# Macaron layer: routed expert feed-forward around biased multi-head attention, with residuals

A Trainium2 kernel in raw Bass, and a series of changes to it. Each change is traced through the code, then its result is given.

`route` sorts 16384 token-expert pairs into 160 blocks of 128 by one-hot comparisons and matmuls, and layer-normalises the 32 row tiles, with GPSIMD computing the inverse deviations. `moe` runs over the blocks with expert weights staged in four `wraw` places, split into high and low halves by the scalar and vector engines, and gathers and scatters rows by indirect DMA. `attend` computes attention per batch with products split in the same way. `final` adds the four weighted expert rows of each token to the residual in a ring of `xt` and `y4` places, even places on the vector engine and odd ones on the scalar engine and GPSIMD. Inside a block, ordering between engines, and between dependent instructions of one engine, is by explicit semaphore counts, apart from matmuls that accumulate in program order.

## The inputs

The reference program's inputs, by name, type and shape:

~~~text
L0_attn_x: float32 [8, 512, 512]
L0_attn_Wqkv: float32 [1536, 512]
L0_attn_b_qkv: float32 [1536]
L0_attn_Wout: float32 [512, 512]
L0_attn_b_out: float32 [512]
L0_ffn_gate_weight: float32 [32, 256, 512]
L0_ffn_up_weight: float32 [32, 256, 512]
L0_ffn_down_weight: float32 [32, 512, 256]
L0_ffn_topk_idx: int32 [4096, 4]
L0_ffn_topk_weight: float32 [4096, 4]
~~~

## The kernel

This version passes the check below. Parts that the changes do not touch are left out, as marked.

~~~python
from contextlib import ExitStack
import concourse.bass as bass
from concourse import mybir
P = 128
ALU = mybir.AluOpType
ACT = mybir.ActivationFunctionType
AX = mybir.AxisListType
F32 = mybir.dt.float32
F32R = mybir.dt.float32r
BF16 = mybir.dt.bfloat16
I32 = mybir.dt.int32
T, D, E, K, I = 4096, 512, 32, 4, 256
B, S, H, HD = 8, 512, 16, 32
NP = T * K
J = NP // P
NB = NP // P + E
NT = T // P
DC = D // P
IC = I // P
WROW = DC * 2 * I + IC * D
GU = DC * 2 * I
NS = 4
SLOT0 = 4
EPS = 1e-5
NEG = -1e30
FAR = 1 << 20
KROWS = 3 * HD + 4
C_ID, C_MQ, C_MK, C_TRI, C_ROW, C_COL, C_ONE = 0, P, 2 * P, 3 * P, 4 * P, 4 * P + 256, 4 * P + 257
C_END = C_ONE + P
def ds(start, size):
    return bass.ds(start, size)
def raw(ap):
    return ap.bitcast(F32)
class Chain:
    def __init__(self, eng, sem, base=0, per=0, turn=0):
        self.eng, self.sem, self.at, self.n = eng, sem, base + turn * per, 0
    def step(self, instruction):
        instruction.then_inc(self.sem, 1)
        self.n += 1
        self.eng.wait_ge(self.sem, self.at + self.n)
def below(b, n):
    return isinstance(b, int) and b < n
def moments(v, spare, st, k):
    v.sem_inc(spare, 1)
    return v.bn_aggr(st[:, k, 6:8], st[:, k, 0:6])
def inverse_deviation(g, spare, done, turn, st, rstd):
    g.sem_inc(spare, 1)
    g.tensor_scalar(rstd[:, 0, :], st[:, :, 7], EPS, None, ALU.add).then_inc(done, 1)
    g.wait_ge(done, turn * 2 + 1)
    g.tensor_tensor(rstd[:, 0, :], rstd[:, 0, :], rstd[:, 1, :], ALU.pow).then_inc(done, 1)
def route(nc, tb, const_d, idx_d, x_d, xn_d):
    with ExitStack() as c:
        sb = lambda name, shape, dt=F32: c.enter_context(nc.sbuf_tensor(f"r_{name}", shape, dt))
        sem = lambda name: c.enter_context(nc.semaphore(f"r_{name}"))
        CH = 8
        NCH = J // CH
        assert NCH == NT // 2
        idx, idxf = sb("idx", [P, J], I32), sb("idxf", [P, J])
        onehot, cum = sb("onehot", [P, E, J]), sb("cum", [P, E, J])
        cnt = sb("cnt", [P, E])
        small = sb("small", [P, 6, E])
        prev, ends, nblk, first, last, off = (small[:, n, :] for n in range(6))
        nblk_i = sb("nblk_i", [P, E], I32)
        pos, posi, posf = sb("pos", [P, J]), sb("posi", [P, 2, J], I32), sb("posf", [P, 2, J])
        eqp = sb("eqp", [P, 2, CH, P], BF16)
        eqc = sb("eqc", [P, 2, CH, NB], BF16)
# ... lines 67 to 72 left out
        ps_cnt = c.enter_context(nc.psum_tensor("r_ps_cnt", [P, 2, E], F32))
        ps_pair = c.enter_context(nc.psum_tensor("r_ps_pair", [P, 2, NB], F32))
# ... lines 75 to 80 left out
        cst = tb["cst"]
        def row(n):
            return cst[:, C_ROW:C_ROW + n]
        with nc.Block() as block:
            @block.sync
            def _(sp):
                sp.dma_start(cst[:, :], const_d).then_inc(s_in, 16)
                sp.dma_start(idx[:, :], idx_d).then_inc(s_in, 16)
                for k in range(4):
                    sp.dma_start(xt[:, k, :], x_d[k * P:(k + 1) * P, :]).then_inc(s_x[k], 16)
                with sp.Fori(0, NT // 4 - 1) as i:
                    for k in range(4):
                        sp.wait_ge(s_ln, i * 4 + (k + 1))
                        sp.dma_start(xn_d[ds((i * 4 + k) * P, P), :], xo[:, k, :]).then_inc(s_o[k], 16)
                        sp.dma_start(xt[:, k, :], x_d[ds((i * 4 + 4 + k) * P, P), :]).then_inc(s_x[k], 16)
                for k in range(4):
                    t = NT - 4 + k
                    sp.wait_ge(s_ln, t + 1)
                    sp.dma_start(xn_d[t * P:(t + 1) * P, :], xo[:, k, :]).then_inc(s_o[k], 16)
                for k in range(4):
                    sp.wait_ge(s_o[k], 16 * (NT // 4))
            @block.vector
            def _(v):
# ... lines 104 to 126 left out
                ch.step(v.tensor_tensor(cum[:, :, :], cum[:, :, :], off.unsqueeze(2).to_broadcast([P, E, J]),
                                        ALU.add))
                ch.step(v.tensor_tensor(cum[:, :, :], cum[:, :, :], onehot[:, :, :], ALU.mult))
                ch.step(v.tensor_reduce(pos[:, :], cum[:, :, :].rearrange("p e j -> p j e"), AX.X, ALU.add))
                ch.step(v.tensor_copy(posi[:, 0, :], pos[:, :]))
                ch.step(v.tensor_scalar(posi[:, 1, :], posi[:, 0, :], 7, None, ALU.arith_shift_right))
                ch.step(v.tensor_scalar(posi[:, 0, :], posi[:, 0, :], P - 1, None, ALU.bitwise_and))
                v.tensor_copy(posf[:, :, :], posi[:, :, :]).then_inc(s_pos, 1)
                v.wait_ge(s_pos, 1)
                def chunk(q, h):
                    v.wait_ge(s_mm, q + 1)
                    v.tensor_tensor(eqp[:, h, :, :],
                                    posf[:, 0, ds(q * CH, CH)].unsqueeze(2).to_broadcast([P, CH, P]),
                                    row(P).unsqueeze(1).to_broadcast([P, CH, P]), ALU.is_equal)
                    v.tensor_tensor(eqc[:, h, :, :],
                                    posf[:, 1, ds(q * CH, CH)].unsqueeze(2).to_broadcast([P, CH, NB]),
                                    row(NB).unsqueeze(1).to_broadcast([P, CH, NB]),
                                    ALU.is_equal).then_inc(s_eq, 1)
                with v.Fori(0, NT // 4) as i:
                    chunk(i * 2, 0)
                    for k in range(4):
                        v.wait_ge(s_x[k], i * 16 + 16)
                        mom = v.bn_stats(st[:, k, 0:6], xt[:, k, :])
                    mom.then_inc(s_stat, 1)
                    v.wait_ge(s_stat, i + 1)
                    for k in range(4):
                        mom = moments(v, s_spare, st, k)
                    mom.then_inc(s_mom, 1)
                    chunk(i * 2 + 1, 1)
                    v.wait_ge(s_rstd, i * 2 + 2)
                    for k in range(4):
                        v.wait_ge(s_o[k], i * 16)
                        v.tensor_scalar(xo[:, k, :], xt[:, k, :], st[:, k, 6:7], rstd[:, 0, k:k + 1],
                                        ALU.subtract, ALU.mult).then_inc(s_ln, 1)
                v.wait_ge(s_mm, NCH + 2)
                ch.step(v.tensor_scalar(pair[:, 0, :], ps_pair[:, 1, :], float(J), -1.0, ALU.mult, ALU.add))
                ch.step(v.tensor_scalar(pair[:, 1, :], ps_pair[:, 0, :], 0.0, float(FAR), ALU.is_equal, ALU.mult))
                ch.step(v.tensor_tensor(pair[:, 0, :], pair[:, 0, :], ps_pair[:, 0, :], ALU.add))
# ... lines 165 to 186 left out
            def _(a):
                with a.Fori(0, NCH // 2) as i:
                    for h in range(2):
                        q = i * 2 + h
                        a.wait_ge(s_eq, q + 1)
                        a.activation(val[:, h, :, 1, :], eqc[:, h, :, :], ACT.Identity,
                                     scale=cst[:, C_COL:C_COL + 1]).then_inc(s_valp, 1)
            @block.gpsimd
            def _(g):
                with g.Fori(0, NCH // 2) as i:
                    for h in range(2):
                        q = i * 2 + h
                        if h:
                            g.wait_ge(s_mom, i + 1)
                            inverse_deviation(g, s_spare_g, s_rstd, i, st, rstd)
                        g.wait_ge(s_eq, q + 1)
                        g.tensor_tensor(val[:, h, :, 0, :], eqc[:, h, :, :],
                                        cst[:, ds(q * CH + (C_ROW + 1), CH)].unsqueeze(2).to_broadcast([P, CH, NB]),
                                        ALU.mult).then_inc(s_valc, 1)
            @block.tensor
            def _(pe):
                pe.sem_inc(s_mm, 2)
                pe.wait_ge(s_cnt, 1)
                pe.matmul(ps_cnt[:, 0, :], cst[:, C_TRI:C_TRI + P], cnt[:, :], start=True, stop=True)
                pe.matmul(ps_cnt[:, 1, :], cst[:, C_ONE:C_ONE + P], cnt[:, :], start=True,
                          stop=True).then_inc(s_pre, 1)
                def place(q, h, first, last):
                    pe.wait_ge(s_valp, q + 1)
                    pe.wait_ge(s_valc, q + 1)
                    for j in range(CH):
                        mm = pe.matmul(ps_pair[:, :, :].rearrange("p a n -> p (a n)"), eqp[:, h, j, :],
                                       val[:, h, j, :, :].rearrange("p a n -> p (a n)"),
                                       start=(first and j == 0), stop=(last and j == CH - 1),
                                       skip_group_check=True)
                    mm.then_inc(s_mm, 1)
                place(0, 0, True, False)
                place(1, 1, False, False)
                with pe.Fori(1, NCH // 2 - 1) as i:
                    for h in range(2):
                        place(i * 2 + h, h, False, False)
                place(NCH - 2, 0, False, False)
                place(NCH - 1, 1, False, True)
def moe(nc, tb, name, w_d, xn_d, y_d):
    with ExitStack() as c:
        sb = lambda n, shape, dt=F32: c.enter_context(nc.sbuf_tensor(f"{name}_{n}", shape, dt))
        ps = lambda n: c.enter_context(nc.psum_tensor(f"{name}_{n}", [P, 2, 512], F32))
        sem = lambda n: c.enter_context(nc.semaphore(f"{name}_{n}"))
        wraw = [sb(f"wraw{r}", [P, WROW]) for r in range(NS)]
        wh, wl = sb("wh", [P, SLOT0 + NS * WROW], F32R), sb("wl", [P, SLOT0 + NS * WROW], F32R)
        it, ip = sb("it", [P, 2], I32), sb("ip", [P, 2], I32)
        xg = sb("xg", [P, 2, D])
        xh, xl = sb("xh", [P, 2, DC, P], F32R), sb("xl", [P, 2, DC, P], F32R)
        sg, hm = sb("sg", [P, 2, I]), sb("hm", [P, 2, I])
        hh, hl = sb("hh", [P, 2, IC, P], F32R), sb("hl", [P, 2, IC, P], F32R)
        ob = sb("ob", [P, 2, D])
        idle = sb("idle", [1, 2 + 2 * NS])
        psx, psg, psh, pso = ps("psx"), ps("psg"), ps("psh"), ps("pso")
        s_raw = [sem(f"raw{r}") for r in range(NS)]
        s_gat = [sem(f"gat{j}") for j in range(2)]
        s_sca = [sem(f"sca{j}") for j in range(2)]
        s_wh, s_wl = [sem("wh0"), sem("wh1")], sem("wl")
        s_zero, s_it, s_ip, s_spare = sem("zero"), sem("it"), sem("ip"), sem("spare")
        s_spare_a, s_spare_v = sem("spare_a"), sem("spare_v")
        s_xt, s_xh, s_xl = sem("xt"), sem("xh"), sem("xl")
        s_gu, s_sg, s_hm = sem("gu"), sem("sg"), sem("hm")
# ... lines 252 to 256 left out
        TOP = SLOT0 + (NS - 1) * WROW
        HALF = WROW // 2
        def entry(eng, which, b):
            return eng.value_load(blk[0:1, which, ds(b, 1)], min_val=0, max_val=(E - 1, TOP)[which])
        def blocks(eng, turn):
            for b in range(NS):
                turn(b, b)
            with eng.Fori(1, NB // NS - 1) as i:
                for r in range(NS):
                    turn(i * NS + r, r)
            for b in range(NB - NS, NB):
                turn(b, b % NS)
        there = lambda b: not isinstance(b, int) or b < NB
        with nc.Block() as block:
            @block.sync
            def _(sp):
                def load(b, r):
                    if not below(b, NS):
                        sp.wait_ge(s_wl, b - (NS - 1))
                    new, e = entry(sp, 1, b), entry(sp, 0, b)
                    with sp.If(new > 0):
                        sp.dma_start(wraw[r][:, :], w_d[ds(e * P, P), :]).then_inc(s_raw[r], 16)
                    with sp.Else():
                        sp.sem_inc(s_raw[r], 16)
                    sp.nop()
                blocks(sp, load)
            @block.gpsimd
            def _(g):
                def gather(b, j):
                    if not below(b, 2):
                        g.wait_ge(s_xt, b - 1)
                    g.tensor_copy(it[:, j:j + 1], tb["tok"][:, ds(b, 1)]).then_inc(s_it, 1)
                    g.wait_ge(s_it, b + 1)
                    g.sem_inc(s_spare, 1)
                    g.indirect_dma_start(xg[:, j, :], None, xn_d, bass.IndirectOffsetOnAxis(it[:, j:j + 1], 0),
                                         bounds_check=tok_max, oob_is_err=False).then_inc(s_gat[j], 16)
                def scatter(b, j):
                    g.wait_ge(s_ob, b + 1)
                    g.tensor_copy(ip[:, j:j + 1], tb["pair"][:, ds(b, 1)]).then_inc(s_ip, 1)
                    g.wait_ge(s_ip, b + 1)
                    g.sem_inc(s_spare, 1)
                    g.indirect_dma_start(y_d, bass.IndirectOffsetOnAxis(ip[:, j:j + 1], 0), ob[:, j, :], None,
                                         bounds_check=pair_max, oob_is_err=False).then_inc(s_sca[j], 16)
                tok_max, pair_max = g.alloc_register(f"{name}_tok_max"), g.alloc_register(f"{name}_pair_max")
                g.reg_mov(tok_max, T - 1)
                g.reg_mov(pair_max, NP - 1)
                g.memset(idle[:, 0:1], 0.0)
                g.memset(xg[:, :, :], 0.0).then_inc(s_zero, 1)
                g.wait_ge(s_zero, 1)
                for b in range(4):
                    gather(b, b % 2)
                with g.Fori(2, NB // 2) as i:
                    for j in range(2):
                        gather(i * 2 + j, j)
                        scatter(i * 2 + (j - 4), j)
                for b in range(NB - 4, NB):
                    scatter(b, b % 2)
                for j in range(2):
                    g.wait_ge(s_sca[j], 16 * (NB // 2))
            @block.tensor
            def _(pe):
                def turn_x(b, j):
                    pe.wait_ge(s_gat[j], rounds(b, j) + 16)
                    if not below(b, 2):
                        pe.wait_ge(s_xl, b - 1)
                    for k in range(DC):
                        mm = pe.transpose(psx[:, j, k * P:(k + 1) * P], xg[:, j, k * P:(k + 1) * P], ident)
                    mm.then_inc(s_xt, 1)
                def gate_up(b, j):
                    at = pe.snap(slot[j], min_val=0, max_val=TOP)
                    pe.wait_ge(s_wl, b + 1)
                    pe.wait_ge(s_xl, b + 1)
                    if not below(b, 2):
                        pe.wait_ge(s_hm, b - 1)
                    for k in range(DC):
                        cols = ds(at + k * 2 * I, 2 * I)
                        for n, (x, w) in enumerate(((xh, wh), (xh, wl), (xl, wh))):
                            mm = pe.matmul(psg[:, j, :], x[:, j, k, :], w[:, cols],
                                           start=(k == 0 and n == 0), stop=(k == DC - 1 and n == 2))
                    mm.then_inc(s_gu, 1)
                def down(b, j):
                    at = pe.snap(slot[j], min_val=0, max_val=TOP)
                    pe.wait_ge(s_hl, b + 1)
                    if not below(b, 2):
                        pe.wait_ge(s_ob, b - 1)
                    for k in range(IC):
                        cols = ds(at + (GU + k * D), D)
                        for n, (h, w) in enumerate(((hh, wh), (hh, wl), (hl, wh))):
                            mm = pe.matmul(pso[:, j, :], h[:, j, k, :], w[:, cols],
                                           start=(k == 0 and n == 0), stop=(k == IC - 1 and n == 2))
                    mm.then_inc(s_dn, 1)
                def turn_h(b, j):
                    pe.wait_ge(s_hm, b + 1)
                    if not below(b, 2):
                        pe.wait_ge(s_hl, b - 1)
                    for k in range(IC):
                        mm = pe.transpose(psh[:, j, k * P:(k + 1) * P], hm[:, j, k * P:(k + 1) * P], ident)
                    mm.then_inc(s_ht, 1)
                slot = [pe.alloc_register(f"{name}_slot{j}") for j in range(2)]
                def find_slot(b, j):
                    pe.reg_load(slot[j], blk[0:1, 2, ds(b, 1)])
                def turn(b, r):
                    j = r % 2
                    gate_up(b, j)
                    if there(b + 1):
                        turn_x(b + 1, 1 - j)
                    if not below(b, 1):
                        down(b - 1, 1 - j)
                    if there(b + 1):
                        find_slot(b + 1, 1 - j)
                    turn_h(b, j)
                turn_x(0, 0)
                find_slot(0, 0)
                blocks(pe, turn)
                down(NB - 1, 1)
            @block.scalar
            def _(a):
# ... lines 374 to 376 left out
                def weights_high(b, r, half):
                    at = a.snap(new[r], min_val=0, max_val=TOP)
                    if half == 0:
                        a.wait_ge(s_raw[r], (b - r) * (16 // NS) + 16)
                        a.sem_inc(s_spare_a, 1)
                        if not below(b, NS):
                            a.wait_ge(s_dn, b - (NS - 1))
                            a.sem_inc(s_spare_a, 1)
                    with a.If(at > 0):
                        a.activation(wh[:, ds(at + half * HALF, HALF)], wraw[r][:, half * HALF:(half + 1) * HALF],
                                     ACT.Copy).then_inc(s_wh[half], 1)
                    with a.Else():
                        a.activation(idle[:, ds(2 + half * NS + r, 1)], idle[:, 0:1], ACT.Copy).then_inc(s_wh[half], 1)
                    a.nop()
                def rows_high(b, j):
                    a.wait_ge(s_xt, b + 1)
                    if not below(b, 2):
                        a.wait_ge(s_gu, b - 1)
                    a.activation(xh[:, j, :, :], psx[:, j, :].rearrange("p (k n) -> p k n", k=DC),
                                 ACT.Copy).then_inc(s_xh, 1)
                def silu(b, j):
                    a.wait_ge(s_gu, b + 1)
# ... lines 399 to 401 left out
                def result(b, j):
                    a.wait_ge(s_dn, b + 1)
                    if not below(b, 2):
                        a.wait_ge(s_sca[j], rounds(b, j))
                    a.activation(ob[:, j, :], pso[:, j, :], ACT.Copy).then_inc(s_ob, 1)
                def product_high(b, j):
                    a.wait_ge(s_ht, b + 1)
                    if not below(b, 2):
                        a.wait_ge(s_dn, b - 1)
                    a.activation(hh[:, j, :, :], psh[:, j, 0:I].rearrange("p (k n) -> p k n", k=IC),
                                 ACT.Copy).then_inc(s_hh, 1)
                def turn(b, r):
                    j = r % 2
                    if there(b + 3):
                        find_new(b + 3, (r + 3) % NS)
                    silu(b, j)
                    if there(b + 1):
                        rows_high(b + 1, 1 - j)
                    if not below(b, 1):
                        result(b - 1, 1 - j)
                    product_high(b, j)
                    if there(b + 3):
                        weights_high(b + 3, (r + 3) % NS, 0)
                    if there(b + 2):
                        weights_high(b + 2, (r + 2) % NS, 1)
# ... lines 427 to 436 left out
            def _(v):
                new = [v.alloc_register(f"{name}_new_v{r}") for r in range(NS)]
                def find_new(b, r):
                    v.reg_load(new[r], blk[0:1, 1, ds(b, 1)])
                def weights_low(b, r, half):
                    at = v.snap(new[r], min_val=0, max_val=TOP)
                    v.wait_ge(s_wh[half], b + 1)
                    v.sem_inc(s_spare_v, 1)
                    with v.If(at > 0):
                        cols = ds(at + half * HALF, HALF)
                        ins = v.tensor_tensor(wl[:, cols], wraw[r][:, half * HALF:(half + 1) * HALF],
                                              wh[:, cols].bitcast(F32), ALU.subtract)
                        if half:
                            ins.then_inc(s_wl, 1)
                    with v.Else():
                        if half:
                            v.memset(idle[:, 1:2], 0.0).then_inc(s_wl, 1)
                        else:
                            v.nop()
                    v.nop()
                def rows_low(b, j):
                    v.wait_ge(s_xh, b + 1)
                    v.tensor_tensor(xl[:, j, :, :], psx[:, j, :].rearrange("p (k n) -> p k n", k=DC),
                                    xh[:, j, :, :].bitcast(F32), ALU.subtract).then_inc(s_xl, 1)
                def product(b, j):
                    v.wait_ge(s_sg, b + 1)
                    if not below(b, 2):
                        v.wait_ge(s_ht, b - 1)
                    v.tensor_tensor(hm[:, j, :], sg[:, j, :], psg[:, j, I:2 * I], ALU.mult).then_inc(s_hm, 1)
                def product_low(b, j):
                    v.wait_ge(s_hh, b + 1)
                    v.tensor_tensor(hl[:, j, :, :], psh[:, j, 0:I].rearrange("p (k n) -> p k n", k=IC),
                                    hh[:, j, :, :].bitcast(F32), ALU.subtract).then_inc(s_hl, 1)
                def turn(b, r):
                    j = r % 2
                    if there(b + 3):
                        find_new(b + 3, (r + 3) % NS)
                    product(b, j)
                    if there(b + 1):
                        rows_low(b + 1, 1 - j)
                    product_low(b, j)
                    if there(b + 3):
                        weights_low(b + 3, (r + 3) % NS, 0)
                    if there(b + 2):
                        weights_low(b + 2, (r + 2) % NS, 1)
                for b in range(3):
                    find_new(b, b)
                    for half in range(2 if b < 2 else 1):
                        weights_low(b, b, half)
                    if b == 0:
                        rows_low(0, 0)
                blocks(v, turn)
def attend(nc, tb, d):
    NG, HG, TB = H // 4, 4, S // P
    CQ = 3 * D
    STK = 16 * (2 * HG + 2)
    SCALE = float(HD) ** -0.5
    RX = 3
    A_AT = range(8, 16)
    RY, NY = 4, TB * K
# ... lines 497 to 510 left out
    FIRST = [("x", t) for t in range(TB)] + [("q", 0), ("k", 0), ("q", 1), ("k", 1), ("m", 0)]
# ... lines 512 to 521 left out
        def number(self, name, i):
            return self.base + self.order.index((name, i))
# ... lines 524 to 537 left out
    with ExitStack() as c:
        sb = lambda n, shape, dt=F32: c.enter_context(nc.sbuf_tensor(f"a_{n}", shape, dt))
        ps = lambda n, shape: c.enter_context(nc.psum_tensor(f"a_{n}", shape, F32))
        sem = lambda n: c.enter_context(nc.semaphore(f"a_{n}"))
# ... lines 542 to 568 left out
        with ExitStack() as c1:
            bias, ones_r = xt[0:H, 0, :], qk3[0:H, 0, 0, :]
            rows, rows_l, ones = xt[32:33, 1:3, :], xth[32:33, 0:2, :], xt[32:34, 0, 0:P]
            sem1 = lambda n: c1.enter_context(nc.semaphore(f"a_{n}"))
# ... lines 573 to 576 left out
            with nc.Block() as block:
                @block.sync
                def _(sp):
                    for i, (k, n) in enumerate(pieces):
                        if i >= RY:
                            sp.wait_ge(s_wl, i - RY + 1)
                        sp.dma_start(y4[:, i % RY, :], d["wqkv"][:, k, n * D:(n + 1) * D] if n < 3
                                     else d["wout"][:, k, :]).then_inc(s_ld[i % RY], 16)
                    sp.wait_ge(s_c, 2)
                    for row in (0, 1):
                        for st_, at in ((stq, 3 * HD), (stk, 3 * HD + 2)):
                            sp.dma_start(raw(st_[at + row:at + row + 1, :, :]),
                                         raw(qk3[0:2 * HG, 0, 0, :])).then_inc(s_rows, 16)
                    sp.wait_ge(s_bl, 1)
                    sp.dma_start(raw(biases[33:34, :, :]), raw(rows_l)).then_inc(s_rows, 16)
                    sp.wait_ge(s_rows, 80)
                @block.scalar
                def _(a):
                    for dst, src in ((bqk[:, :], d["bqk"]), (rows, d["bvo"]), (wk[:, :], d["wk"]),
                                     (bias, d["bias"])):
                        a.dma_start(dst, src).then_inc(s_in, 16)
                    for i, (k, n) in enumerate(pieces):
                        a.wait_ge(s_ld[i % RY], 16 * (i // RY + 1))
                        a.activation(half(0, k, n), y4[:, i % RY, :], ACT.Copy,
                                     scale=1.0 if n else SCALE).then_inc(s_wh, 1)
                    a.wait_ge(s_in, 64)
                    a.activation(bqk[:, 0:DC], bqk[:, 0:DC], ACT.Copy, scale=SCALE)
                    a.activation(biases[32:33, :, :], rows, ACT.Copy).then_inc(s_bh, 1)
                @block.vector
                def _(v):
                    for i, (k, n) in enumerate(pieces):
                        v.wait_ge(s_wh, i + 1)
                        v.scalar_tensor_tensor(half(1, k, n), y4[:, i % RY, :], 1.0 if n else SCALE,
                                               half(0, k, n).bitcast(F32), ALU.mult,
                                               ALU.subtract).then_inc(s_wl, 1)
                    v.wait_ge(s_bh, 1)
                    v.tensor_tensor(rows_l, rows, biases[32:33, :, :].bitcast(F32), ALU.subtract).then_inc(s_bl, 1)
                @block.gpsimd
                def _(g):
                    g.memset(ones, 1.0)
                    g.memset(bias_r[:, 1, :].bitcast(F32), 1.0).then_inc(s_c, 1)
                    g.wait_ge(s_c, 1)
                    g.tensor_copy(ones2, ones)
                    g.tensor_copy(ones_r, bias_r[:, 1, :].bitcast(F32)).then_inc(s_c, 1)
                    g.wait_ge(s_c, 2)
                    g.wait_ge(s_in, 64)
                    g.tensor_copy(bias_r[:, 0, :], bias).then_inc(s_c, 1)
                    g.wait_ge(s_c, 3)
                    g.tensor_tensor(bias_r[:, 1, :], bias, bias_r[:, 0, :].bitcast(F32), ALU.subtract)
                    g.tensor_copy(masks[:, :, :], cst[:, C_ID:C_ID + 3 * P].rearrange("p (m n) -> p m n", m=3))
                    g.tensor_scalar(wk[:, :], wk[:, :], 0.5, None, ALU.mult)
                    g.memset(rstd[:, :, 1, :], -0.5)
# ... lines 629 to 643 left out
        with nc.Block() as block:
            @block.sync
            def _(sp):
# ... lines 647 to 667 left out
                def stacks(u, g4):
# ... lines 669 to 672 left out
                    for j in range(HG):
                        rows = slice(j * HD, (j + 1) * HD)
                        for n, to in enumerate((stq, stk)):
                            sp.dma_start(raw(to[0:3 * HD, slot + j, :]), raw(qk3[rows, n, :, :])).then_inc(s_stk, 16)
                    for r in range(2):
                        sp.dma_start(raw(stk[3 * HD + r:3 * HD + r + 1, slot:slot + HG, :]),
# ... lines 679 to 715 left out
            def _(g):
                def inverse(b, which, mom, rd):
                    g.wait_ge(mom, b + 1)
                    inverse_deviation(g, s_spare_g, rd, b, st[:, which, :, :], rstd[:, which, :, :])
                def split_context(b, g4):
                    u = b * NG + g4
                    g.wait_ge(s_ct, u + 1)
                    g.sem_inc(s_spare_g, 1)
                    g.wait_ge(s_w, b * NU + N0)
                    g.sem_inc(s_spare_g, 1)
                    g.tensor_copy(cth[:, g4, :], ct[:, :]).then_inc(s_cc, 1)
                    g.wait_ge(s_cc, u + 1)
                    g.tensor_tensor(ctl[:, g4, :], ct[:, :], cth[:, g4, :].bitcast(F32),
                                    ALU.subtract).then_inc(s_ch, 1)
                def outputs(b):
                    at = ds(b * S, S)
                    g.wait_ge(s_x2, b + 1)
                    g.sem_inc(s_spare_g, 1)
                    g.dma_start(d["x2"][at, :].rearrange("(t p) n -> p t n", p=P), x2[:, :, :]).then_inc(s_x2o, 16)
                    inverse(b, 1, s_mom2, s_rd2)
                    for t in range(TB):
                        g.wait_ge(s_n2, b * TB + (t + 1))
                        g.sem_inc(s_spare_g, 1)
                        g.dma_start(d["xn"][ds(b * S + t * P, P), :], xn[:, t % RX, :]).then_inc(s_n2o[t % RX], 16)
                def batch(b):
                    last = whole(b)
                    for g4 in range(NG):
                        if g4 == 1 and not last:
                            inverse(b + 1, 0, s_mom, s_rd)
                        split_context(b, g4)
                    outputs(b)
                inverse(0, 0, s_mom, s_rd)
                with g.Fori(0, B - 1) as b:
                    batch(b)
                batch(B - 1)
                g.wait_ge(s_x2o, 16 * B)
                for r in range(RX):
                    g.wait_ge(s_n2o[r], stored(B, r))
            @block.tensor
            def _(pe):
                def take(bk, name, i):
# ... lines 757 to 760 left out
                    return psw[:, bk.bank(name, i), :]
                def product(out, lhs, rhs, chunks, begun=False):
                    for k in chunks:
                        for n, (p, q) in enumerate(((0, 0), (0, 1), (1, 0))):
# ... lines 765 to 776 left out
                def project(out, g4, n, chunks):
                    cols = slice(n * D + g4 * P, n * D + (g4 + 1) * P)
                    return product(out, [lambda k, w=w: w[:, k, cols] for w in wqkv],
                                   [lambda k, x=x: x[:, k, :] for x in (xth, xtl)], chunks)
                def scores_row(u, slot, j, *tiles):
                    h = slot * HG + j
                    for t in tiles:
# ... lines 784 to 789 left out
                        pe.matmul(psa[:, t % 2, t * P:(t + 1) * P], masks[:, 0, :], masks[:, 1, :],
                                  start=False, stop=True).then_inc(s_a, 1)
                def turn_maxima(bk, u, i, slot):
                    out = take(bk, "m", i)
                    pe.wait_ge(s_am, u * 16 + 16)
                    pe.transpose(out[0:HG * TB, 0:P], mx[:, slot, :], ident).then_inc(s_w, 1)
                def values(bk, tiles):
                    for t in tiles:
# ... lines 798 to 819 left out
                def attention(bk, b, g, qk_on, a_on):
# ... lines 821 to 824 left out
                    for kt in range(TB):
                        for j in range(HG):
# ... lines 827 to 831 left out
                            pe.matmul(psb[:, n % 2, 0:P], masks[:, 0, :], masks[:, 2, :],
                                      start=False, stop=True).then_inc(s_b, 1)
                            if kt == 0 and qk_on:
                                if j == 0:
# ... lines 836 to 890 left out
            def _(a):
# ... lines 892 to 899 left out
                def rows_high(bk, b):
                    for t in range(TB):
                        a.wait_ge(s_w, bk.number("x", t) + 1)
                        a.activation(xth[:, :, t * P:(t + 1) * P],
                                     psw[:, bk.bank("x", t), :].rearrange("p (k n) -> p k n", k=DC),
                                     ACT.Copy).then_inc(s_xh, 1)
                def values(bk):
                    for t in range(TB):
                        a.wait_ge(s_w, bk.number("v", t) + 1)
                        a.activation(vt[:, t, :], psw[:, bk.bank("v", t), :], ACT.Copy).then_inc(s_wfa, 1)
                def probabilities(u, kt):
                    for j in range(HG):
# ... lines 912 to 915 left out
                        a.activation(pt[kt % 2][:, j, 0:S - kt * P], psb[:, n % 2, 0:S - kt * P],
                                     ACT.Exp).then_inc(s_e, 1)
                def maxima(u, slot):
                    a.wait_ge(s_mh, u * 2 + 2)
                    for r, m in enumerate((mh, ml)):
# ... lines 921 to 949 left out
            def _(v):
# ... lines 951 to 960 left out
                def means(b):
# ... lines 962 to 966 left out
                    for t in range(TB):
                        ins = moments(v, s_spare_v, st[:, 0, :, :], t)
                    ins.then_inc(s_mom, 1)
                def normed(out, src, which, t):
                    return v.tensor_scalar(out, src, st[:, which, t, 6:7], rstd[:, which, 0, t:t + 1],
                                           ALU.subtract, ALU.mult)
                def row(bk, b, t):
                    if t == 0:
                        v.wait_ge(s_rd, b * 2 + 2)
                    if t >= RX:
                        v.wait_ge(s_w, bk.number("x", t - RX) + 1)
                    elif not bk.first:
                        v.wait_ge(s_n2o[t], stored(b - 1, t))
                    normed(xn[:, t % RX, :], xt[:, t, :], 0, t).then_inc(s_xn, 1)
                def row_low(bk, b, t):
                    v.wait_ge(s_xh, b * TB + (t + 1))
                    at = slice(t * P, (t + 1) * P)
                    v.tensor_tensor(xtl[:, :, at], psw[:, bk.bank("x", t), :].rearrange("p (k n) -> p k n", k=DC),
                                    xth[:, :, at].bitcast(F32), ALU.subtract).then_inc(s_wfd, 1)
                def low(bk, u, i, g4, n):
                    v.wait_ge(s_qc, u * 2 + (n + 1))
# ... lines 988 to 990 left out
                    if n:
                        v.memset(free[:, :], 0.0).then_inc(s_qh, 1)
                def maxima(u, slot, j):
                    for t in range(TB):
                        n = j * TB + t
# ... lines 996 to 1080 left out
                    maxima(0, 0, j)
                negated(bk, 0, 0)
                with v.Fori(0, B - 1) as b:
                    batch(b)
                batch(B - 1)
def final(nc, tb, d, out_d):
    with ExitStack() as c:
        sb = lambda n, shape, dt=F32: c.enter_context(nc.sbuf_tensor(f"z_{n}", shape, dt))
        sem = lambda n: c.enter_context(nc.semaphore(f"z_{n}"))
        R = 8
        y4, xt = sb("y4", [P, R, K, D]), sb("xt", [P, R, D])
        wk = sb("wk", [P, NT * K])
        s_w, s_w2 = sem("w"), sem("w2")
        s_in = [sem(f"in{r}") for r in range(R)]
        s_out = [sem(f"out{r}") for r in range(R)]
        s_done = [sem("done_v"), sem("done_g")]
        s_acc_v, s_acc_g, s_scaled, s_spare_s = sem("acc_v"), sem("acc_g"), sem("scaled"), sem("spare_s")
        with nc.Block() as block:
            @block.sync
            def _(sp):
                sp.dma_start(wk[:, :], d["wk"]).then_inc(s_w, 16)
                def load(i, r):
                    t = i * R + r
                    sp.dma_start(y4[:, r, :, :], d["y"][ds(t * (P * K), P * K), :].rearrange(
                        "(p k) n -> p k n", k=K)).then_inc(s_in[r], 16)
                    sp.dma_start(xt[:, r, :], d["x2"][ds(t * P, P), :]).then_inc(s_in[r], 16)
                def store(i, r):
                    sp.wait_ge(s_done[r % 2], i * (R // 2) + (r // 2 + 1))
                    sp.sem_inc(s_spare_s, 1)
                    sp.dma_start(out_d[ds((i * R + r) * P, P), :], xt[:, r, :]).then_inc(s_out[r], 16)
                def turn(i, last):
                    for r in range(R):
                        store(i, r)
                        r2, i2 = (r + R // 2) % R, i + r // (R // 2)
                        if not (last and r >= R // 2):
                            sp.wait_ge(s_out[r2], i2 * 16)
                            sp.sem_inc(s_spare_s, 1)
                            load(i2, r2)
                for r in range(R // 2):
                    load(0, r)
                with sp.Fori(0, NT // R - 1) as i:
                    turn(i, False)
                turn(NT // R - 1, True)
                for r in range(R):
                    sp.wait_ge(s_out[r], NT // R * 16)
            @block.vector
            def _(v):
                v.wait_ge(s_w, 16)
                v.tensor_scalar(wk[:, :], wk[:, :], 0.5, None, ALU.mult).then_inc(s_w2, 1)
                v.wait_ge(s_w2, 1)
                with v.Fori(0, NT // R) as i:
                    for m, r in enumerate(range(0, R, 2)):
                        t, at = i * R + r, i * (R // 2 * (K - 1)) + m * (K - 1)
                        v.wait_ge(s_in[r], i * 32 + 32)
                        for k in range(K):
                            if k:
                                v.wait_ge(s_acc_v, at + k)
                            v.scalar_tensor_tensor(xt[:, r, :], y4[:, r, k, :], wk[:, ds(t * K + k, 1)],
                                                   xt[:, r, :], ALU.mult, ALU.add).then_inc(
                                                       s_acc_v if k < K - 1 else s_done[0], 1)
            @block.scalar
            def _(a):
                a.wait_ge(s_w2, 1)
                with a.Fori(0, NT // R) as i:
                    for r in range(1, R, 2):
                        t = i * R + r
                        a.wait_ge(s_in[r], i * 32 + 32)
                        for k in range(K):
                            ins = a.activation(y4[:, r, k, :], y4[:, r, k, :], ACT.Copy,
                                               scale=wk[:, ds(t * K + k, 1)])
                        ins.then_inc(s_scaled, 1)
            @block.gpsimd
            def _(g):
                with g.Fori(0, NT // R) as i:
                    for m, r in enumerate(range(1, R, 2)):
                        at = i * (R // 2 * (K - 1)) + m * (K - 1)
                        g.wait_ge(s_scaled, i * (R // 2) + (m + 1))
                        for k in range(K):
                            if k:
                                g.wait_ge(s_acc_g, at + k)
                            g.tensor_tensor(xt[:, r, :], xt[:, r, :], y4[:, r, k, :], ALU.add).then_inc(
                                s_acc_g if k < K - 1 else s_done[1], 1)
def macaron(nc, x, idx, wk, w, wqkv, bqk, bvo, wout, const, bias, out):
    with ExitStack() as c:
        sb = lambda n, shape, dt=F32: c.enter_context(nc.sbuf_tensor(n, shape, dt))
        tb = {"cst": sb("cst", [P, C_END]),
              "pair": sb("pair", [P, NB], I32),
              "tok": sb("tok", [P, NB], I32),
              "blk": sb("blk", [1, 3, NB + 2], I32)}
        hbm = lambda n, shape: nc.dram_tensor(n, shape, F32, kind="Internal").ap()
        xn = hbm("xn_rows", (T, D))
# ... lines 1172 to 1195 left out
def kernel(L0_attn_x, L0_attn_Wqkv, L0_attn_b_qkv, L0_attn_Wout, L0_attn_b_out, L0_ffn_gate_weight,
# ... lines 1197 to 1220 left out
    args = [nc.dram_tensor(n, a.shape, mybir.dt.from_np(a.dtype), kind="ExternalInput").ap()
            for n, a in arrays.items()]
    out = nc.dram_tensor("out", (T, D), F32, kind="ExternalOutput").ap()
# ... lines 1224 to 1227 left out
~~~

## The check

Each version is built for the chip and then run in the instruction-level simulator with its race detector on. The run must end, and the outputs must be finite and agree with the reference within bounds. A version can fail by a data race (a PSUM bank conflict among them), a semaphore race, a deadlock, NaN or inf, wrong values, a read of memory that it has not written, or a refusal by the build. The simulator fills memory that was never written with NaN and refuses most reads of bytes that still belong to an earlier tile.

## Change 1, to the kernel above

~~~diff
--- before.py
+++ after.py
@@ -1087,13 +1087,13 @@
     with ExitStack() as c:
         sb = lambda n, shape, dt=F32: c.enter_context(nc.sbuf_tensor(f"z_{n}", shape, dt))
         sem = lambda n: c.enter_context(nc.semaphore(f"z_{n}"))
-        R = 8
+        R = 4
         y4, xt = sb("y4", [P, R, K, D]), sb("xt", [P, R, D])
         wk = sb("wk", [P, NT * K])
         s_w, s_w2 = sem("w"), sem("w2")
         s_in = [sem(f"in{r}") for r in range(R)]
         s_out = [sem(f"out{r}") for r in range(R)]
-        s_done = [sem("done_v"), sem("done_g")]
+        s_done = [sem(f"done{r}") for r in range(R)]
         s_acc_v, s_acc_g, s_scaled, s_spare_s = sem("acc_v"), sem("acc_g"), sem("scaled"), sem("spare_s")
         with nc.Block() as block:
             @block.sync
@@ -1105,7 +1105,7 @@
                         "(p k) n -> p k n", k=K)).then_inc(s_in[r], 16)
                     sp.dma_start(xt[:, r, :], d["x2"][ds(t * P, P), :]).then_inc(s_in[r], 16)
                 def store(i, r):
-                    sp.wait_ge(s_done[r % 2], i * (R // 2) + (r // 2 + 1))
+                    sp.wait_ge(s_done[r], i + 1)
                     sp.sem_inc(s_spare_s, 1)
                     sp.dma_start(out_d[ds((i * R + r) * P, P), :], xt[:, r, :]).then_inc(s_out[r], 16)
                 def turn(i, last):
@@ -1137,7 +1137,7 @@
                                 v.wait_ge(s_acc_v, at + k)
                             v.scalar_tensor_tensor(xt[:, r, :], y4[:, r, k, :], wk[:, ds(t * K + k, 1)],
                                                    xt[:, r, :], ALU.mult, ALU.add).then_inc(
-                                                       s_acc_v if k < K - 1 else s_done[0], 1)
+                                                       s_acc_v if k < K - 1 else s_done[r], 1)
             @block.scalar
             def _(a):
                 a.wait_ge(s_w2, 1)
@@ -1159,7 +1159,7 @@
                             if k:
                                 g.wait_ge(s_acc_g, at + k)
                             g.tensor_tensor(xt[:, r, :], xt[:, r, :], y4[:, r, k, :], ALU.add).then_inc(
-                                s_acc_g if k < K - 1 else s_done[1], 1)
+                                s_acc_g if k < K - 1 else s_done[r], 1)
 def macaron(nc, x, idx, wk, w, wqkv, bqk, bvo, wout, const, bias, out):
     with ExitStack() as c:
         sb = lambda n, shape, dt=F32: c.enter_context(nc.sbuf_tensor(n, shape, dt))
~~~

The change halves the ring in `final` from eight places to four and replaces the two per-engine `s_done` semaphores with one for each place. Two things are to be checked: whether `s_done[r]` reaches `i + 1` only after the last accumulation into `xt[:, r, :]` of turn `i`, and whether the `s_out[r2]` wait in `turn` covers the last store from the place that `load` refills.

Even places are accumulated by the vector engine, odd ones by GPSIMD. For k = 0, 1, 2 an accumulation adds 1 to `s_acc_v` or `s_acc_g`; for k = 3 it adds 1 to `s_done[r]`. With `R = 4` each engine owns two places, so a turn adds 2 · 3 = 6 to its count. That is what `at = i * (R // 2 * (K - 1)) + m * (K - 1)` allows for, and step k > 0 waits for `at + k`. The k = 3 step starts after the other three have landed, and it alone brings `s_done[r]` to i + 1.

In `turn`, r = 0, 1 refill places 2, 3 with i2 = i, and r = 2, 3 refill places 0, 1 with i2 = i + 1. Place r2 has then been stored in turns 0 to i2 - 1: i2 stores of 16 each, exactly the awaited `i2 * 16`. Each store waited for `s_done[r2]`, so the reads of `y4` have ended too. The last turn skips r ≥ 2, which leaves 8 loads and 8 stores a place, and the closing waits ask for 128.

Verdict: it passes the check.

Result: the version passed the check.

## Change 2, on top of change 1

~~~diff
--- before.py
+++ after.py
@@ -54,7 +54,6 @@
         sem = lambda name: c.enter_context(nc.semaphore(f"r_{name}"))
         CH = 8
         NCH = J // CH
-        assert NCH == NT // 2
         idx, idxf = sb("idx", [P, J], I32), sb("idxf", [P, J])
         onehot, cum = sb("onehot", [P, E, J]), sb("cum", [P, E, J])
         cnt = sb("cnt", [P, E])
@@ -133,17 +132,18 @@
                 ch.step(v.tensor_scalar(posi[:, 0, :], posi[:, 0, :], P - 1, None, ALU.bitwise_and))
                 v.tensor_copy(posf[:, :, :], posi[:, :, :]).then_inc(s_pos, 1)
                 v.wait_ge(s_pos, 1)
-                def chunk(q, h):
-                    v.wait_ge(s_mm, q + 1)
-                    v.tensor_tensor(eqp[:, h, :, :],
-                                    posf[:, 0, ds(q * CH, CH)].unsqueeze(2).to_broadcast([P, CH, P]),
-                                    row(P).unsqueeze(1).to_broadcast([P, CH, P]), ALU.is_equal)
-                    v.tensor_tensor(eqc[:, h, :, :],
-                                    posf[:, 1, ds(q * CH, CH)].unsqueeze(2).to_broadcast([P, CH, NB]),
-                                    row(NB).unsqueeze(1).to_broadcast([P, CH, NB]),
-                                    ALU.is_equal).then_inc(s_eq, 1)
+                with v.Fori(0, NCH // 2) as i:
+                    for h in range(2):
+                        q = i * 2 + h
+                        v.wait_ge(s_mm, q + 1)
+                        v.tensor_tensor(eqp[:, h, :, :],
+                                        posf[:, 0, ds(q * CH, CH)].unsqueeze(2).to_broadcast([P, CH, P]),
+                                        row(P).unsqueeze(1).to_broadcast([P, CH, P]), ALU.is_equal)
+                        v.tensor_tensor(eqc[:, h, :, :],
+                                        posf[:, 1, ds(q * CH, CH)].unsqueeze(2).to_broadcast([P, CH, NB]),
+                                        row(NB).unsqueeze(1).to_broadcast([P, CH, NB]),
+                                        ALU.is_equal).then_inc(s_eq, 1)
                 with v.Fori(0, NT // 4) as i:
-                    chunk(i * 2, 0)
                     for k in range(4):
                         v.wait_ge(s_x[k], i * 16 + 16)
                         mom = v.bn_stats(st[:, k, 0:6], xt[:, k, :])
@@ -152,7 +152,6 @@
                     for k in range(4):
                         mom = moments(v, s_spare, st, k)
                     mom.then_inc(s_mom, 1)
-                    chunk(i * 2 + 1, 1)
                     v.wait_ge(s_rstd, i * 2 + 2)
                     for k in range(4):
                         v.wait_ge(s_o[k], i * 16)
@@ -196,13 +195,13 @@
                 with g.Fori(0, NCH // 2) as i:
                     for h in range(2):
                         q = i * 2 + h
-                        if h:
-                            g.wait_ge(s_mom, i + 1)
-                            inverse_deviation(g, s_spare_g, s_rstd, i, st, rstd)
                         g.wait_ge(s_eq, q + 1)
                         g.tensor_tensor(val[:, h, :, 0, :], eqc[:, h, :, :],
                                         cst[:, ds(q * CH + (C_ROW + 1), CH)].unsqueeze(2).to_broadcast([P, CH, NB]),
                                         ALU.mult).then_inc(s_valc, 1)
+                with g.Fori(0, NT // 4) as i:
+                    g.wait_ge(s_mom, i + 1)
+                    inverse_deviation(g, s_spare_g, s_rstd, i, st, rstd)
             @block.tensor
             def _(pe):
                 pe.sem_inc(s_mm, 2)
@@ -239,7 +238,7 @@
         sg, hm = sb("sg", [P, 2, I]), sb("hm", [P, 2, I])
         hh, hl = sb("hh", [P, 2, IC, P], F32R), sb("hl", [P, 2, IC, P], F32R)
         ob = sb("ob", [P, 2, D])
-        idle = sb("idle", [1, 2 + 2 * NS])
+        idle = sb("idle", [1, 4])
         psx, psg, psh, pso = ps("psx"), ps("psg"), ps("psh"), ps("pso")
         s_raw = [sem(f"raw{r}") for r in range(NS)]
         s_gat = [sem(f"gat{j}") for j in range(2)]
@@ -386,7 +385,7 @@
                         a.activation(wh[:, ds(at + half * HALF, HALF)], wraw[r][:, half * HALF:(half + 1) * HALF],
                                      ACT.Copy).then_inc(s_wh[half], 1)
                     with a.Else():
-                        a.activation(idle[:, ds(2 + half * NS + r, 1)], idle[:, 0:1], ACT.Copy).then_inc(s_wh[half], 1)
+                        a.activation(idle[:, 2 + half:3 + half], idle[:, 0:1], ACT.Copy).then_inc(s_wh[half], 1)
                     a.nop()
                 def rows_high(b, j):
                     a.wait_ge(s_xt, b + 1)
@@ -1108,19 +1107,16 @@
                     sp.wait_ge(s_done[r], i + 1)
                     sp.sem_inc(s_spare_s, 1)
                     sp.dma_start(out_d[ds((i * R + r) * P, P), :], xt[:, r, :]).then_inc(s_out[r], 16)
-                def turn(i, last):
+                for r in range(R):
+                    load(0, r)
+                with sp.Fori(0, NT // R - 1) as i:
                     for r in range(R):
                         store(i, r)
-                        r2, i2 = (r + R // 2) % R, i + r // (R // 2)
-                        if not (last and r >= R // 2):
-                            sp.wait_ge(s_out[r2], i2 * 16)
-                            sp.sem_inc(s_spare_s, 1)
-                            load(i2, r2)
-                for r in range(R // 2):
-                    load(0, r)
-                with sp.Fori(0, NT // R - 1) as i:
-                    turn(i, False)
-                turn(NT // R - 1, True)
+                        sp.wait_ge(s_out[r], i * 16 + 16)
+                        sp.sem_inc(s_spare_s, 1)
+                        load(i + 1, r)
+                for r in range(R):
+                    store(NT // R - 1, r)
                 for r in range(R):
                     sp.wait_ge(s_out[r], NT // R * 16)
             @block.vector
~~~

The change moves the layer norm in `route` into loops of its own, shrinks `idle` to four columns, and makes `final` refill each place right after its store. Two things are to be checked: whether successive `weights_high` writes to `idle[:, 2 + half:3 + half]` are ordered with each other, and whether `inverse_deviation` overwrites `rstd` only after the vector engine has read the previous turn's values.

When a block keeps its expert, `weights_high` takes the `Else` branch, and every half-0 copy there writes column 2 of `idle`. The first expert, at the average of 16384 / 32 = 512 pairs, fills blocks 0 to 3, so blocks 1 and 2 both take that branch. For b below `NS` the only wait in `weights_high` is on `s_raw[r]`. Block 2's count comes from `sp.sem_inc(s_raw[r], 16)`, and `load(2, 2)` waits for nothing.

Block 1's increment of `s_wh[0]` is awaited by the vector engine alone. Its `weights_low(2, 2, 0)` stands ahead of `product(0, 0)`, so nothing carries that completion back before block 2's copy. Two unordered writes to column 2 are a data race. Nothing reads the column, so a chip would lose nothing; only the detector's rule is broken.

For `rstd`, turn i - 1's reads increment `s_ln`; `sync` waits for it before reloading `xt`. `s_x[k]`, `s_stat` and `s_mom` then lead to GPSIMD's next write, so that place holds.

Verdict: it fails with a data race.

Result: the version failed with a data race.

~~~text
RaceCondition: Single-core race (core 0)
WRITE(f1_idle) without proper synchronization with prior op WRITE(f1_idle) which is Activation instruction #20, but this WRITE is only synchronized with Activation instructions through #16.
Prior Instruction I-2156 : ACT Activation out=[dt.float32@f1_idle_set+2:[[4, 1], [1, 1]]] in=[dt.float32@f1_idle_set:[[4, 1], [1, 1]], 0, 1, 0] func=ActivationFunctionType.Copy  update:S[f1_wh0]++1
Current Instruction I-2187 : ACT Activation out=[dt.float32@f1_idle_set+2:[[4, 1], [1, 1]]] in=[dt.float32@f1_idle_set:[[4, 1], [1, 1]], 0, 1, 0] func=ActivationFunctionType.Copy  update:S[f1_wh0]++1
~~~

## Change 3, on top of change 1

~~~diff
--- before.py
+++ after.py
@@ -143,11 +143,11 @@
                                     row(NB).unsqueeze(1).to_broadcast([P, CH, NB]),
                                     ALU.is_equal).then_inc(s_eq, 1)
                 with v.Fori(0, NT // 4) as i:
-                    chunk(i * 2, 0)
                     for k in range(4):
                         v.wait_ge(s_x[k], i * 16 + 16)
                         mom = v.bn_stats(st[:, k, 0:6], xt[:, k, :])
                     mom.then_inc(s_stat, 1)
+                    chunk(i * 2, 0)
                     v.wait_ge(s_stat, i + 1)
                     for k in range(4):
                         mom = moments(v, s_spare, st, k)
@@ -323,7 +323,7 @@
                         mm = pe.transpose(psx[:, j, k * P:(k + 1) * P], xg[:, j, k * P:(k + 1) * P], ident)
                     mm.then_inc(s_xt, 1)
                 def gate_up(b, j):
-                    at = pe.snap(slot[j], min_val=0, max_val=TOP)
+                    at = pe.snap(slot[j], min_val=0, max_val=SLOT0 + 2 * WROW)
                     pe.wait_ge(s_wl, b + 1)
                     pe.wait_ge(s_xl, b + 1)
                     if not below(b, 2):
@@ -335,7 +335,7 @@
                                            start=(k == 0 and n == 0), stop=(k == DC - 1 and n == 2))
                     mm.then_inc(s_gu, 1)
                 def down(b, j):
-                    at = pe.snap(slot[j], min_val=0, max_val=TOP)
+                    at = pe.snap(slot[j], min_val=0, max_val=SLOT0 + 2 * WROW)
                     pe.wait_ge(s_hl, b + 1)
                     if not below(b, 2):
                         pe.wait_ge(s_ob, b - 1)
@@ -1108,19 +1108,16 @@
                     sp.wait_ge(s_done[r], i + 1)
                     sp.sem_inc(s_spare_s, 1)
                     sp.dma_start(out_d[ds((i * R + r) * P, P), :], xt[:, r, :]).then_inc(s_out[r], 16)
-                def turn(i, last):
+                for r in range(R):
+                    load(0, r)
+                with sp.Fori(0, NT // R - 1) as i:
                     for r in range(R):
                         store(i, r)
-                        r2, i2 = (r + R // 2) % R, i + r // (R // 2)
-                        if not (last and r >= R // 2):
-                            sp.wait_ge(s_out[r2], i2 * 16)
-                            sp.sem_inc(s_spare_s, 1)
-                            load(i2, r2)
-                for r in range(R // 2):
-                    load(0, r)
-                with sp.Fori(0, NT // R - 1) as i:
-                    turn(i, False)
-                turn(NT // R - 1, True)
+                        sp.wait_ge(s_out[r], i * 16 + 16)
+                        sp.sem_inc(s_spare_s, 1)
+                        load(i + 1, r)
+                for r in range(R):
+                    store(NT // R - 1, r)
                 for r in range(R):
                     sp.wait_ge(s_out[r], NT // R * 16)
             @block.vector
~~~

The change moves the first `chunk` of each turn behind `bn_stats`, lowers the `snap` bound in `gate_up` and `down`, and refills each place in `final` right after its store. Two things are to be checked: whether matmuls at offsets from `slot[j]` stay correct and ordered under `SLOT0 + 2 * WROW`, and whether `load(i + 1, r)` starts only after all uses of that place have ended.

`find_slot` loads `slot[j]` from row 2 of `blk`, and the matmuls address `wh` and `wl` at that value plus a constant. `max_val` declares the range that the slice is taken to fit; in the printed lines the `reg_load` in `find_slot` alone writes `slot[j]`. `WROW` is 2048 + 1024 = 3072, so the last slice from `TOP` ends at 4 + 4 · 3072 = 12292, the width of `wh`, and a register that holds `TOP` still addresses inside `wh`; from the new bound the last slice ends at 9220. Order rests on counts that the bound leaves alone: `s_wl` ≥ b + 1, `s_hl` ≥ b + 1, and `s_dn` ≥ b - 3 before a slot is rewritten.

In `final`, the k = 3 accumulation raises `s_done[r]` to i + 1 after the other three. `store(i, r)` waits for it, and `s_out[r]` ≥ 16i + 16 means i + 1 stores have landed. No reader of the place remains when `load(i + 1, r)` starts.

The moved `chunk(i * 2, 0)` needs `s_mm` ≥ 2i + 1. That count starts at 2, so it asks for places 0 to 2i - 2, all fed by earlier turns.

Verdict: it passes the check.

Result: the version passed the check.

## Change 4, on top of change 3

~~~diff
--- before.py
+++ after.py
@@ -54,7 +54,6 @@
         sem = lambda name: c.enter_context(nc.semaphore(f"r_{name}"))
         CH = 8
         NCH = J // CH
-        assert NCH == NT // 2
         idx, idxf = sb("idx", [P, J], I32), sb("idxf", [P, J])
         onehot, cum = sb("onehot", [P, E, J]), sb("cum", [P, E, J])
         cnt = sb("cnt", [P, E])
@@ -133,26 +132,26 @@
                 ch.step(v.tensor_scalar(posi[:, 0, :], posi[:, 0, :], P - 1, None, ALU.bitwise_and))
                 v.tensor_copy(posf[:, :, :], posi[:, :, :]).then_inc(s_pos, 1)
                 v.wait_ge(s_pos, 1)
-                def chunk(q, h):
-                    v.wait_ge(s_mm, q + 1)
-                    v.tensor_tensor(eqp[:, h, :, :],
-                                    posf[:, 0, ds(q * CH, CH)].unsqueeze(2).to_broadcast([P, CH, P]),
-                                    row(P).unsqueeze(1).to_broadcast([P, CH, P]), ALU.is_equal)
-                    v.tensor_tensor(eqc[:, h, :, :],
-                                    posf[:, 1, ds(q * CH, CH)].unsqueeze(2).to_broadcast([P, CH, NB]),
-                                    row(NB).unsqueeze(1).to_broadcast([P, CH, NB]),
-                                    ALU.is_equal).then_inc(s_eq, 1)
+                with v.Fori(0, NCH // 2) as i:
+                    for h in range(2):
+                        q = i * 2 + h
+                        v.wait_ge(s_mm, q + 1)
+                        v.tensor_tensor(eqp[:, h, :, :],
+                                        posf[:, 0, ds(q * CH, CH)].unsqueeze(2).to_broadcast([P, CH, P]),
+                                        row(P).unsqueeze(1).to_broadcast([P, CH, P]), ALU.is_equal)
+                        v.tensor_tensor(eqc[:, h, :, :],
+                                        posf[:, 1, ds(q * CH, CH)].unsqueeze(2).to_broadcast([P, CH, NB]),
+                                        row(NB).unsqueeze(1).to_broadcast([P, CH, NB]),
+                                        ALU.is_equal).then_inc(s_eq, 1)
                 with v.Fori(0, NT // 4) as i:
                     for k in range(4):
                         v.wait_ge(s_x[k], i * 16 + 16)
                         mom = v.bn_stats(st[:, k, 0:6], xt[:, k, :])
                     mom.then_inc(s_stat, 1)
-                    chunk(i * 2, 0)
                     v.wait_ge(s_stat, i + 1)
                     for k in range(4):
                         mom = moments(v, s_spare, st, k)
                     mom.then_inc(s_mom, 1)
-                    chunk(i * 2 + 1, 1)
                     v.wait_ge(s_rstd, i * 2 + 2)
                     for k in range(4):
                         v.wait_ge(s_o[k], i * 16)
@@ -196,13 +195,13 @@
                 with g.Fori(0, NCH // 2) as i:
                     for h in range(2):
                         q = i * 2 + h
-                        if h:
-                            g.wait_ge(s_mom, i + 1)
-                            inverse_deviation(g, s_spare_g, s_rstd, i, st, rstd)
                         g.wait_ge(s_eq, q + 1)
                         g.tensor_tensor(val[:, h, :, 0, :], eqc[:, h, :, :],
                                         cst[:, ds(q * CH + (C_ROW + 1), CH)].unsqueeze(2).to_broadcast([P, CH, NB]),
                                         ALU.mult).then_inc(s_valc, 1)
+                with g.Fori(0, NT // 4) as i:
+                    g.wait_ge(s_mom, i + 1)
+                    inverse_deviation(g, s_spare_g, s_rstd, i, st, rstd)
             @block.tensor
             def _(pe):
                 pe.sem_inc(s_mm, 2)
@@ -323,7 +322,7 @@
                         mm = pe.transpose(psx[:, j, k * P:(k + 1) * P], xg[:, j, k * P:(k + 1) * P], ident)
                     mm.then_inc(s_xt, 1)
                 def gate_up(b, j):
-                    at = pe.snap(slot[j], min_val=0, max_val=SLOT0 + 2 * WROW)
+                    at = pe.snap(slot[j], min_val=0, max_val=TOP)
                     pe.wait_ge(s_wl, b + 1)
                     pe.wait_ge(s_xl, b + 1)
                     if not below(b, 2):
~~~

The change gives the chunks and the layer norm in `route` separate loops on the vector and GPSIMD engines and restores the `gate_up` bound to `TOP`. Two things are to be checked: whether the waits on `s_mm`, `s_eq`, `s_valc`, `s_mom` and `s_rstd` can all be met in the new order, and whether `inverse_deviation` overwrites `rstd` only after the previous turn's reads.

The tensor engine starts `s_mm` at 2 and adds 1 per `place`, so chunk q's wait for q + 1 asks for `place(q - 2)`. That needs `s_valp` and `s_valc` at q - 1, both produced from `s_eq` ≥ q - 1, which chunk q - 2 has given. GPSIMD's first loop now waits on `s_eq` alone, so all 16 chunks drain. Then the two layer-norm loops run 8 turns each: the vector engine raises `s_mom` to i + 1, and `inverse_deviation` raises `s_rstd` to 2i + 1 and 2i + 2, the count awaited by `v.wait_ge(s_rstd, i * 2 + 2)`. After 16 places `s_mm` is 18, which is `NCH + 2`.

The four reads of `rstd` in turn i - 1 bring `s_ln` to 4i. `sync` waits for each before it reloads `xt[:, k, :]`, and the vector engine waits for `s_x[k]` ≥ 16i + 16 before `bn_stats`. `s_stat` and then `s_mom` ≥ i + 1 lead from there to GPSIMD's next write of `rstd`. Those reads had also waited for `s_rstd` ≥ 2i, so GPSIMD's own previous `ALU.pow` is ordered by the same chain.

Verdict: it passes the check.

Result: the version passed the check.

## Change 5, on top of change 3

~~~diff
--- before.py
+++ after.py
@@ -203,6 +203,9 @@
                         g.tensor_tensor(val[:, h, :, 0, :], eqc[:, h, :, :],
                                         cst[:, ds(q * CH + (C_ROW + 1), CH)].unsqueeze(2).to_broadcast([P, CH, NB]),
                                         ALU.mult).then_inc(s_valc, 1)
+                with g.Fori(0, NT // 4) as i:
+                    g.wait_ge(s_mom, i + 1)
+                    inverse_deviation(g, s_spare_g, s_rstd, i, st, rstd)
             @block.tensor
             def _(pe):
                 pe.sem_inc(s_mm, 2)
@@ -323,7 +326,7 @@
                         mm = pe.transpose(psx[:, j, k * P:(k + 1) * P], xg[:, j, k * P:(k + 1) * P], ident)
                     mm.then_inc(s_xt, 1)
                 def gate_up(b, j):
-                    at = pe.snap(slot[j], min_val=0, max_val=SLOT0 + 2 * WROW)
+                    at = pe.snap(slot[j], min_val=0, max_val=TOP)
                     pe.wait_ge(s_wl, b + 1)
                     pe.wait_ge(s_xl, b + 1)
                     if not below(b, 2):
@@ -335,7 +338,7 @@
                                            start=(k == 0 and n == 0), stop=(k == DC - 1 and n == 2))
                     mm.then_inc(s_gu, 1)
                 def down(b, j):
-                    at = pe.snap(slot[j], min_val=0, max_val=SLOT0 + 2 * WROW)
+                    at = pe.snap(slot[j], min_val=0, max_val=TOP)
                     pe.wait_ge(s_hl, b + 1)
                     if not below(b, 2):
                         pe.wait_ge(s_ob, b - 1)
~~~

The change adds a GPSIMD loop of `inverse_deviation` calls after the existing chunk loop in `route` and restores the `snap` bounds in `gate_up` and `down` to `TOP`. Two things are to be checked: whether the added loop's writes to `rstd` are ordered against the vector engine's reads, and whether each `s_rstd` wait inside `inverse_deviation` covers the `tensor_scalar` issued just before it.

GPSIMD's existing loop ends with turn 7: it waits for `s_mom` ≥ 8, issues the `tensor_scalar`, waits for `s_rstd` ≥ 15, issues the `ALU.pow` that brings `s_rstd` to 16, then forms the last `val` chunk after `s_eq` ≥ 16. That chunk's `s_eq` increment precedes the vector engine's wait for `s_rstd` ≥ 16, so it says nothing about the `ALU.pow`. The added loop's first wait, `s_mom` ≥ 1, passes at once on a count of 8.

Its `tensor_scalar` then writes `rstd[:, 0, :]` with no wait for 16 on `s_rstd`, and is unordered with GPSIMD's own `ALU.pow` into the same bytes: a data race. The vector engine's turn 7 reads are unordered with this write as well, so a chip could use variance plus `EPS` as the factor. The `ALU.pow` always stands ahead on the same queue, so that pair conflicts whatever the vector engine's timing.

The inner wait, `turn * 2 + 1` = 1, is also already met and covers nothing; that second fault touches the added loop's own `ALU.pow`.

Verdict: it fails with a data race.

Result: the version failed with a data race.

~~~text
RaceCondition: Single-core race (core 0)
WRITE(r_rstd) without proper synchronization with prior op WRITE(r_rstd) which is Pool instruction #43, but this WRITE is only synchronized with Pool instructions through #42.
Prior Instruction I-368 :  PL TensorTensor wait:S[r_rstd]>=R[Pool_tmp_350] out=[dt.float32@r_rstd_set:[[8, 128], [1, 4]]] in=[dt.float32@r_rstd_set:[[8, 128], [1, 4]], dt.float32@r_rstd_set+4:[[8, 128], [1, 4]]] op=AluOpType.pow  update:S[r_rstd]++1
Current Instruction I-392 :  PL TensorScalarPtr out=[dt.float32@r_rstd_set:[[8, 128], [1, 4]]] in=[dt.float32@r_st_set+7:[[32, 128], [8, 4]], 0.00001] op0=AluOpType.add reverse0=False op1=AluOpType.bypass reverse1=False apply_transpose=False is_tensor_scalar_addr=False is_scalar_tensor_tensor=False is_tensor_tensor_scan=False negate_second_output=False  update:S[r_rstd]++1
~~~
